# A change to a kernel

A Trainium2 kernel in raw Bass for eight cores. Each change is traced through the code before it is run; then its result is given, and at the end why.

## The inputs

From the reference program:

~~~python
kernel_name = 'mk_seq_postln_d1_jaxref_2048_4ccf0b'
~~~

The reference program's inputs, by name, type and shape, before any split over the cores:

~~~text
L0_attn_hidden_states: float32 [1, 8192, 2048]
L0_attn_wq: float32 [2048, 2048]
L0_attn_bq: float32 [2048]
L0_attn_wk: float32 [2048, 2048]
L0_attn_bk: float32 [2048]
L0_attn_wv: float32 [2048, 2048]
L0_attn_bv: float32 [2048]
L0_attn_wo: float32 [2048, 2048]
L0_attn_bo: float32 [2048]
L0_ffn_w_up: float32 [4096, 2048]
L0_ffn_w_down: float32 [2048, 4096]
~~~

## The kernel

This version passes the check below. Parts that the changes do not touch are left out, as marked.

~~~python
import math
import contextlib
import numpy as np
import concourse.bass as bass
import concourse.mybir as mybir
from concourse.ap import AP
from concourse.bass_utils import run_bass_kernel_spmd
F32 = mybir.dt.float32
BF16 = mybir.dt.bfloat16
F16 = mybir.dt.float16
F8 = mybir.dt.float8e4
AX = mybir.AluOpType
ACT = mybir.ActivationFunctionType
AXL = mybir.AxisListType
S, D, DF = 8192, 2048, 4096
NH, NCORES = 16, 8
T, NT = 1024, 8
NQ = 104
NWIN, QW, KW = 13, 8, 80
GW = NWIN * 128
NCH, NFCH = 16, 32
# ... lines 22 to 26 left out
RND = 12582912.0
# ... lines 28 to 30 left out
NXR = 64
XRW = 1792
NREST = 4 * XRW
OWN0 = 7 * 128
NPAIR = 64
class Sig:
    def __init__(self, sem, name, marks):
        self.sem, self.name, self.n = sem, name, 0
        self.marks, self.seen = marks, {}
    def up(self, inst, key=None, by=1):
        inst.then_inc(self.sem, by)
        self.n += by
        if key is not None:
            self.seen[key] = self.n
        return inst
    def dma(self, inst, key=None):
        return self.up(inst, key, 16)
# ... lines 48 to 64 left out
def _stage(inputs):
# ... lines 66 to 94 left out
    for c in range(NCORES):
# ... lines 96 to 105 left out
        for h in range(NH):
            for i in range(QW):
                for j in range(10 * i, 10 * i + 10):
                    mask[h * QW + i, 0, j] = ISQD
                    slot = (NWIN - 1) * QW + i
                    if slot < nq and q0 + (NWIN - 1) * KW + j < S:
# ... lines 112 to 115 left out
        m["xt_own"] = np.ascontiguousarray(
            own.reshape(NT, 128, NCH, 128).transpose(0, 3, 2, 1)
            .reshape(NT, 128, D))
        m["xr"] = np.ascontiguousarray(
            xr.reshape(4, XRW, NCH, 128).transpose(2, 0, 3, 1)
            .reshape(NXR, 128, XRW))
# ... lines 122 to 137 left out
def build_program(marks):
# ... lines 139 to 144 left out
    xto_d = din("xt_own", [NT, 128, D])
    xr_d = din("xr", [NXR, 128, XRW])
# ... lines 147 to 153 left out
    wup_d = din("wup", [NFCH, 128, D])
    wdn_d = din("wdn", [NFCH, 128, D])
# ... lines 156 to 158 left out
    bo_d = din("bo", [1, D])
# ... lines 160 to 166 left out
    with contextlib.ExitStack() as stk:
        ent = stk.enter_context
        def sig(name):
            s = Sig(ent(nc.semaphore(name)), name, marks)
            sigs.append(s)
            return s
        mem = ent(nc.sbuf_tensor("mem", [128, 53184], F32))
        pb = [ent(nc.psum_tensor(f"pb{i}", [128, 512], F32)) for i in range(8)]
        def at(off, cols, dt=F32):
            n = cols * {F32: 4, BF16: 2, F16: 2, F8: 1}[dt] // 4
            v = mem.ap()[:, off // 4: off // 4 + n]
            return v if dt == F32 else v.bitcast(dt)
        R1, R2, R3, R4, R5, R6 = (106496, 131072, 159744, 186368, 193024,
                                  199680)
        gsb = at(0, NCH * GW)
        wsl = [at(R1 + 8192 * i, D) for i in range(3)]
        raw = [at(R2 + 8192 * i, D) for i in range(3)]
        xpart = at(R6 + 5952, NXR)
        wpart = at(R6 + 6208, NWIN * NCH)
        xqt = at(R3, NCH * NQ)
        qsb = at(R3 + 6656, D)
        bqb = at(R3 + 14848, D)
        gsl = [at(8192 * i, D) for i in range(13)]
        rsl = [at(R3 + 8192 * i, D) for i in range(3)]
        xwt = [at(155648 + 5120 * i, NCH * KW) for i in range(6)] + \
            [at(R1 + 16384, NCH * KW)]
# ... lines 193 to 199 stand in the diff
        abc = at(R5, GW)
        mask = at(R6, 2 * (KW + 1))
        sm = at(R6 + 704, NWIN * (KW + 1))
        diag = at(R4, GW)
        onesb = at(R6 + 4928, 128, BF16)
        hh4 = at(R6 + 5952, 2048, BF16)
        ident = at(R6 + 10048, 128)
        ones = at(R6 + 10560, 128)
        ident16 = at(R6 + 11072, 128, F16)
        bkt = at(R6 + 11328, NH)
        bvt = at(R6 + 11392, NH)
        stats = at(R6 + 11456, 400)
# ... lines 212 to 217 left out
        smax, ssum, sem_, sdinv, sa = (stat(NWIN) for _ in range(5))
        csv = stat(NH)
        xs1, xs2 = stat(NH), stat(NH)
        wtot, wscale, winv, wtmp = (stat(2) for _ in range(4))
        zsq, zvar, zsd, zr, zu, zmx, hk = (stat(NT) for _ in range(7))
        tmp = stat(16)
        ytmp = stat(16)
        ysa, yqa, ysb, yqb = (stat(NT) for _ in range(4))
        o2s = stat(NT)
        negr = stat(1)
        xh = [at((0 if t < 4 else 65536) + t % 4 * 8192, D, BF16)
              for t in range(NT)]
# ... lines 230 to 236 stand in the diff
        q16 = at(114688, D, F16)
        cb = at(118784, 1024)
        sqd = at(186368, D, BF16)
        bh = at(122880, D, BF16)
        bl = at(126976, D, BF16)
        fmh = at(176128, D, BF16)
        fml = at(180224, D, BF16)
        udump = at(190464, D, BF16)
        ddump = at(40960, D, BF16)
        hq = [at(8192 * t, DF, BF16) for t in range(NT)]
        G = [at(65536 + 16384 * i, DF) for i in range(4)]
        upr = [at(155648 + 4096 * i, 2 * D, F8) for i in range(3)]
# ... lines 249 to 251 left out
        rp = [at(184320 + 2048 * i, 512) for i in range(2)]
        HL = 5
        hh = [at(188416 + 2048 * i, 512, BF16) for i in range(HL)]
        hl = [at(188416 + 2048 * i + 1024, 512, BF16) for i in range(HL)]
        dn = [at(65536 + 16384 * i, 8 * D, F8) for i in range(2)]
        yo = [184320, 192512, 155648, 98304, 106496, 114688, 122880, 163840]
        y = [at(o, D) for o in yo]
        mb = at(172032, D)
        ydump = at(180224, D, BF16)
        d_c, d_q, d_bo, d_hh = sig("d_c"), sig("d_q"), sig("d_bo"), sig("d_hh")
        d_bq = sig("d_bq")
        d_wg = [sig(f"d_wg{i}") for i in range(13)]
# ... lines 264 to 276 stand in the diff
        v_y, a_y, p_y = sig("v_y"), sig("a_y"), sig("p_y")
        def bcast_rows(src, n):
            return AP(src.tensor, src.offset, [[0, n], [1, D]])
        slot_sets = {
            "q": [(gsl[i], d_wg[i]) for i in range(13)],
            "k": [(wsl[i], d_ww[i]) for i in range(3)] +
                 [(rsl[i], d_wr[i]) for i in range(3)],
            "v": [(rsl[1], d_wr[1]), (rsl[2], d_wr[2]), (wsl[2], d_ww[2]),
                  (rsl[0], d_wr[0]), (wsl[1], d_ww[1]), (wsl[0], d_ww[0])],
            "o": [(gsl[i], d_wg[i]) for i in range(4, 8)] +
                 [(wsl[i], d_ww[i]) for i in (1, 0, 2)],
        }
# ... lines 289 to 300 left out
        for t in range(2, NT):
            ring("f", t, 4)
            ring("q", t - 2, 2)
        ring("q", NT - 2, 2)
        ring("q", NT - 1, 2)
# ... lines 306 to 323 left out
            if q < 1 or q > 3:
                return []
            a, b = 2 * (q - 1), 2 * (q - 1) + 1
            out = [(a, k) for k in range(9) if k // 2 == s - 2]
            out += [(b, k) for k in range(9) if k == s - 6]
            return out
        def flips_at(m):
            q, s = m // 16, m % 16
            if 1 <= q <= 3 and s in (7, 8):
                return [(2 * (q - 1), 2 * (s - 7) + k) for k in range(2)]
            if 1 <= q <= 3 and s == 15:
                return [(2 * (q - 1) + 1, k) for k in range(2)]
# ... lines 336 to 368 stand in the diff
            [(2, t) for t in range(8)] + [(3, t) for t in range(8)]
        def sync_prog(sp):
            def weight(i):
                src = (wq_d, wk_d, wv_d, wo_d)[i // 16]
                dst, sem = wslot(i)
                sem.dma(sp.dma_start(
                    out=dst[:, :],
                    in_=src[i % 16 * 128:i % 16 * 128 + 128, :]), i)
            d_q.dma(sp.dma_start(out=xqt[:, :], in_=xq_d), "all")
            for i in range(4):
                weight(i)
            d_c.dma(sp.dma_start(out=ident[:, :], in_=ident_d), "id")
            d_c.dma(sp.dma_start(out=bkt[:, :], in_=bk_d))
            d_c.dma(sp.dma_start(out=bvt[:, :], in_=bv_d))
            d_c.dma(sp.dma_start(out=mask[:, :], in_=mask_d), "all")
            for i in range(4, 10):
                weight(i)
            d_bq.dma(sp.dma_start(out=bqb[0:1, :], in_=bq_d), "all")
            for i in range(10, 13):
                weight(i)
            for i in range(13, 16):
                sp.wait_ge(p_at.sem, p_at["w", i - 13])
# ... lines 391 to 393 left out
            sp.wait_ge(p_at.sem, p_at["qt", 3])
            for i in range(19, 22):
                weight(i)
            for i in range(22, 32):
                sp.wait_ge(p_at.sem, p_at["w", i - 6])
                weight(i)
            def keys(w):
                if w >= 7:
                    sp.wait_ge(p_at.sem, p_at["xt", w - 7, 3])
                    sp.wait_ge(v_x.sem, v_x["wr", w - 7])
                else:
                    sp.wait_ge(p_at.sem,
                               p_at["w", (26, 27, 27, 30, 31, 31, 31)[w]])
                k = xtslot(w)
                d_xt[k].dma(sp.dma_start(out=xwt[k][:, :], in_=xwt_d[w]), w)
            for w in range(NWIN):
                keys(w)
            for i, w in ((32, 7), (33, 9), (34, 10), (35, 12)):
                sp.wait_ge(p_at.sem, p_at["xt", w, 3])
                sp.wait_ge(v_x.sem, v_x["wr", w])
                weight(i)
            for i, w in ((36, 11), (37, 12)):
                sp.wait_ge(p_at.sem, p_at["g", w, 3])
                weight(i)
# ... lines 418 to 428 stand in the diff
            sp.wait_ge(v_at.sem, v_at["band"])
            d_bp.dma(sp.dma_start(out=band_park, in_=band[0:NQ, :]), "all")
            for m in range(16):
                sp.wait_ge(a_w.sem, a_w["sgn", 0, 2 * m + 1])
                d_pk[m % 3].dma(sp.dma_start(out=wup_park[m],
                                             in_=uprb[m % 3][:, :]), m)
            for m in range(16, NPAIR):
                sp.wait_ge(p_f.sem, p_f["up", m - 3])
                if m < 19:
                    sp.wait_ge(d_pk[(m - 3) % 3].sem, d_pk[(m - 3) % 3][m - 3])
                sp.wait_ge(d_pk[m % 16 % 3].sem, d_pk[m % 16 % 3][m % 16])
                d_up[m % 3].dma(sp.dma_start(out=uprb[m % 3][:, :],
                                             in_=wup_park[m % 16]), m)
            def own(t):
                d_yi[t].dma(sp.dma_start(
                    out=y[t][:, :], in_=x_own[t * 128:(t + 1) * 128, :]), t)
            sp.wait_ge(p_f.sem, p_f["up", NPAIR - 1])
# ... lines 446 to 457 left out
            sp.wait_ge(d_bp.sem, d_bp["all"])
            d_m.dma(sp.dma_start(out=mb[:, :],
                                 in_=bcast_rows(band_park[NQ - 1:NQ, :], 128)),
                    "all")
            sp.wait_ge(v_y.sem, v_y["m", 6])
            d_m7.dma(sp.dma_start(out=mb[0:NQ, :], in_=band_park))
            d_m7.dma(sp.dma_start(
                out=mb[NQ:128, :],
                in_=bcast_rows(band_park[NQ - 1:NQ, :], 128 - NQ)), "all")
            for t in range(NT):
                sp.wait_ge(v_y.sem, v_y["y", t])
                d_yo.dma(sp.dma_start(out=y_out[t * 128:(t + 1) * 128, :],
                                      in_=y[t][:, :]), t)
            sp.wait_ge(d_yo.sem, d_yo[NT - 1])
        def gpsimd_prog(gp):
            last = {}
            for s in range(NLOAD):
                k = place(s)
                if k in last:
                    sg, key = raw_free(last[k])
# ... lines 478 to 502 stand in the diff
            seen_by = {}
            def claim(b):
                if b in seen_by:
                    s, key = seen_by[b]
                    te.wait_ge(s.sem, s[key])
            te.wait_ge(d_q.sem, d_q["all"])
            for cc in range(NCH):
                wt, sem = wslot(cc)
                te.wait_ge(sem.sem, sem[cc])
                for ns in range(4):
                    mm = te.matmul(
                        pb[ns][0:NQ, :], xqt[:, cc * NQ:(cc + 1) * NQ],
                        wt[:, ns * 512:(ns + 1) * 512],
                        start=(cc == 0), stop=False)
                if cc == NCH - 1:
                    te.wait_ge(v_at.sem, v_at["consts"])
                    te.wait_ge(d_bq.sem, d_bq["all"])
# ... lines 520 to 525 left out
            te.wait_ge(d_c.sem, d_c["all"])
# ... lines 527 to 671 left out
            te.wait_ge(d_bo.sem, d_bo["all"])
            for ns in range(4):
                claim(4 + ns)
                te.matmul(pb[4 + ns][0:NQ, :], ones[0:1, 0:NQ],
                          bob[0:1, ns * 512:(ns + 1) * 512],
# ... lines 677 to 691 left out
            p = p_z
# ... lines 693 to 707 left out
            def meanrow():
                te.wait_ge(a_z.sem, a_z["bf"])
                te.wait_ge(v_z.sem, v_z["bf"])
                for g in range(4):
                    b = bank("m", 0, g)
                    for j in range(4):
                        for ts in range(2):
                            c0 = (4 * g + j) * 128 + NQ
                            mm = te.matmul(
                                pb[b][0:128 - NQ, :],
                                (bh if ts == 0 else bl)[:, c0:c0 + 128 - NQ],
# ... lines 719 to 722 left out
            def hadx(t, g):
                b = bank("f", t, g)
                if g == 0:
                    te.wait_ge(v_z.sem, v_z["xl", t])
                for j in range(4):
                    c0 = (4 * g + j) * 128
                    for src in (xh[t], xl[t]) + ((bh, bl) if t == 7 else ()):
                        mm = te.matmul(
                            pb[b][:, :], src[:, c0:c0 + 128],
                            hh4[:, j * 512:(j + 1) * 512],
                            start=(j == 0 and src is xh[t]),
                            stop=(t == 7 and j == 3 and src is bl))
# ... lines 735 to 766 left out
            te.wait_ge(d_hh.sem, d_hh["all"])
# ... lines 768 to 771 left out
            for t in range(NT):
# ... lines 773 to 776 left out
            flipq(NT - 2)
            wsum(0, 0)
            flipq(NT - 1)
            p = p_f
            def up_proj(m):
# ... lines 782 to 785 left out
                if m < 16:
                    te.wait_ge(a_w.sem, a_w["sgn", 0, 2 * m + 1])
                else:
                    te.wait_ge(d_up[m % 3].sem, d_up[m % 3][m])
                for c in range(2):
                    for cc in range(NCH):
                        c0 = c * D + cc * 128
                        mm = te.matmul(
                            pb[b][:, c * 256:(c + 1) * 256],
                            upr[m % 3][:, c0:c0 + 128],
# ... lines 796 to 799 left out
            def had2(t, g):
# ... lines 801 to 804 left out
                for j in range(4):
                    n, c0 = n0 + j // 2, j % 2 * 256 + t % 2 * 128
                    for ts in range(2):
                        src = (hh if ts == 0 else hl)[n % HL]
                        mm = te.matmul(
                            pb[b][:, :], src[:, c0:c0 + 128],
# ... lines 811 to 835 left out
            for n, (q, t) in enumerate(downs):
# ... lines 837 to 846 left out
                for fc in range(NFCH):
                    if fc % 4 == 0 and t == 0:
                        i = 8 * q + fc // 4
                        te.wait_ge(a_w.sem, a_w["sgn", 1, i])
                    c0 = fc * 512
                    mm = te.matmul(
                        pb[b][:, :], hq[t][:, fc * 128:(fc + 1) * 128],
                        dn[q % 2][:, c0:c0 + 512],
                        start=(fc == 0), stop=(fc == NFCH - 1))
                p_y.up(mm, ("dn", q, t))
                seen_by[b] = (v_y, ("e", q, t))
        def vector_prog(ve):
            v_at.up(ve.memset(ones[:, :], 1.0))
            v_at.up(ve.memset(sm[:, :], 0.0))
            v_at.up(ve.memset(onesb[0:1, :], 1.0))
# ... lines 862 to 871 stand in the diff
                ve.wait_ge(d_xt[k].sem, d_xt[k][w])
                v_x.up(ve.tensor_reduce(
                    wpart[:, w * NCH:(w + 1) * NCH],
                    apx(xwt[k], 0, [[KW, NCH], [1, KW]]), AXL.X,
                    AX.add), ("wr", w))
            add_tiles(0, 17)
            v = v_at
            ve.wait_ge(p_at.sem, p_at["w", 15])
            for ns in range(2):
                c = slice(ns * 512, (ns + 1) * 512)
                v.up(ve.tensor_copy(qsb[0:NQ, c], pb[ns][0:NQ, :]), ("q", ns))
            ve.wait_ge(d_c.sem, d_c["all"])
            v.up(ve.tensor_copy(ident16[:, :], ident[:, :]))
            for k in range(4):
                ve.wait_ge(p_at.sem, p_at["qt", k])
                v.up(ve.tensor_copy(qtt[:, k * 4 * NQ:(k + 1) * 4 * NQ],
                                    pb[4 + k][:, 0:4 * NQ]), ("qt", k))
            for k in range(4):
                ve.wait_ge(p_at.sem, p_at["beta", k])
# ... lines 891 to 895 left out
            def softmax(bi, tiles):
                w0, nb = SBATCH[bi]
                n1 = KW + 1
                full = apx(sm, w0 * n1, [[n1, nb], [1, n1]])
                body = apx(sm, w0 * n1, [[n1, nb], [1, KW]])
                em = apx(sm, w0 * n1 + KW, [[n1, nb]])
                cut = [s[:, w0:w0 + nb] for s in (smax, ssum, sem_, sdinv, sa)]
                ve.wait_ge(v.sem, v.n)
                ve.wait_ge(p_at.sem, p_at["s", w0 + nb - 1])
                n0 = nb - (1 if bi == NB - 1 else 0)
                v.up(ve.tensor_tensor(
                    apx(sm, w0 * n1, [[n1, n0], [1, KW]]),
                    apx(pb[bi % 2].ap(), 0, [[KW, n0], [1, KW]]),
                    apx(mask, 0, [[0, n0], [1, KW]]), AX.mult),
                    ("s", bi) if bi < NB - 1 else None)
                if bi == NB - 1:
                    v.up(ve.tensor_tensor(
                        sm[:, (NWIN - 1) * n1:(NWIN - 1) * n1 + KW],
                        pb[bi % 2][:, (nb - 1) * KW:nb * KW],
                        mask[:, n1:n1 + KW], AX.mult), ("s", bi))
                ve.wait_ge(v.sem, v.n)
                v.up(ve.tensor_reduce(cut[0], full, AXL.X, AX.max))
                ve.wait_ge(v.sem, v.n)
                v.up(ve.tensor_tensor(full, full, apx(smax, w0, [[1, nb], [0, n1]]),
                                      AX.subtract),
                     ("d", bi))
                add_tiles(*tiles)
                ve.wait_ge(a_at.sem, a_at["e", bi])
                v.up(ve.tensor_reduce(cut[1], full, AXL.X, AX.add))
                v.up(ve.tensor_copy(cut[2], em))
                ve.wait_ge(v.sem, v.n)
                v.up(ve.scalar_tensor_tensor(cut[1], cut[2], float(S - n1),
                                             cut[1], AX.mult, AX.add))
                ve.wait_ge(v.sem, v.n)
                v.up(ve.reciprocal(cut[3], cut[1]))
                v.up(ve.tensor_tensor(
                    body, body, apx(sem_, w0, [[1, nb], [0, KW]]),
                    AX.subtract))
                ve.wait_ge(v.sem, v.n)
                v.up(ve.tensor_tensor(cut[4], cut[2], cut[3], AX.mult))
                v.up(ve.tensor_tensor(
# ... lines 937 to 968 stand in the diff
                ve.wait_ge(v.sem, v.n)
                v.up(ve.tensor_tensor(xs1[:, c], xs1[:, c], xs2[:, c],
                                      AX.add))
                ve.wait_ge(v.sem, v.n)
                v.up(ve.tensor_scalar(
                    apx(gsb, 4 * g * GW + (NWIN - 1) * 128 + QW - 1,
                        [[GW, 4], [QW, NH]]),
                    apx(xs1, 4 * g, [[1, 4], [0, NH]]), 1.0 / S, None,
                    AX.mult), ("cs", g))
            ve.wait_ge(v_x.sem, v_x["wr", NWIN - 1])
            v.up(ve.tensor_reduce(
                xs2[:, :], apx(wpart, 0, [[1, NCH], [NCH, NWIN]]), AXL.X,
                AX.add))
            ve.wait_ge(a_at.sem, a_at["g", NWIN - 1, 3])
            colsum(0)
            v.up(ve.tensor_tensor(
                apx(diag, 0, [[128, NWIN], [1, 128]]),
                apx(ident, 0, [[0, NWIN], [1, 128]]),
# ... lines 987 to 993 stand in the diff
                           0.0))
            ve.wait_ge(p_at.sem, p_at["w", 47])
            for b in range(4):
                v.up(ve.tensor_copy(csv[:, 4 * b:4 * b + 4],
                                    apx(pb[b].ap(), NQ - 1, [[NQ, 4]])))
            ve.wait_ge(v.sem, v.n)
            for h in range(NH):
                v.up(ve.scalar_tensor_tensor(
                    apx(ctxt, h * NQ, [[QW, NWIN], [1, QW]]),
                    apx(abc, h * QW, [[128, NWIN], [1, QW]]),
                    csv[:, h:h + 1],
                    apx(pb[h // 4].ap(), h % 4 * NQ, [[QW, NWIN], [1, QW]]),
                    AX.mult, AX.add), ("cx", h) if h < NH - 1 else "cx")
            def low(t):
# ... lines 1008 to 1016 stand in the diff
                c = slice(ns * 512, (ns + 1) * 512)
                v.up(ve.tensor_copy(band[0:NQ, c], pb[4 + ns][0:NQ, :]),
                     "band")
            def recip(v, dst, src, scr):
                ve.wait_ge(v.sem, v.n)
                v.up(ve.reciprocal(dst, src))
                ve.wait_ge(v.sem, v.n)
                v.up(ve.tensor_tensor(scr, src, dst, AX.mult))
                ve.wait_ge(v.sem, v.n)
                v.up(ve.tensor_scalar(scr, scr, -1.0, 2.0, AX.mult, AX.add))
                ve.wait_ge(v.sem, v.n)
                v.up(ve.tensor_tensor(dst, dst, scr, AX.mult))
                ve.wait_ge(v.sem, v.n)
            def wsum(m):
                ve.wait_ge(a_w.sem, a_w["abs", m, 31])
                v_w.up(ve.tensor_reduce(wtot[:, m:m + 1],
                                        wabs[:, 32 * m:32 * m + 32],
                                        AXL.X, AX.add), ("sum", m))
            def wscl(m, b):
                c = slice(m, m + 1)
                ve.wait_ge(p_w.sem, p_w[m])
                v_w.up(ve.tensor_scalar(wscale[:, c], pb[b][:, 0:1], WMEAN,
                                        EPS, AX.mult, AX.max), ("tot", m))
                recip(v_w, winv[:, c], wscale[:, c], wtmp[:, c])
            def wround(m, j):
                s = sgn_slot(m, j)
                k = place(s)
                ve.wait_ge(d_r[k].sem, d_r[k][s])
# ... lines 1045 to 1051 stand in the diff
                c0 = 4 * k * 128
                ve.wait_ge(a_z.sem, a_z["bh", k])
                v.up(ve.scalar_tensor_tensor(
                    apx(bl, c0, [[128, 4], [1, NQ]]),
                    apx(pb[zb["b", 0, k]].ap(), 0, [[NQ, 4], [1, NQ]]), 1.0,
                    apx(bh, c0, [[128, 4], [1, NQ]]),
                    AX.bypass, AX.subtract), ("bl", k))
            ve.wait_ge(v.sem, v.n)
            v.up(ve.tensor_copy(apx(bl, NQ, [[128, NCH], [1, 128 - NQ]]),
                                apx(bl, NQ - 1, [[128, NCH], [0, 128 - NQ]])),
                 "bf")
            for g in range(4):
                c = slice(g * 512, (g + 1) * 512)
                ve.wait_ge(a_z.sem, a_z["mh", g])
# ... lines 1066 to 1073 stand in the diff
                if g == 1:
                    ve.wait_ge(v.sem, v.n)
                one = cb[:, g // 2 * 512:g // 2 * 512 + 512]
                two = pb[zb["f", t, g]][:, :]
                o = (g - 1) * 512
                v.up(ve.tensor_tensor(fc_[:, o:o + 512], one, two, AX.add))
                v.up(ve.tensor_tensor(fc_[:, o + 512:o + 1024], one, two,
                                      AX.subtract), ("bf", t, g))
            def bsum(t):
                ve.wait_ge(v.sem, v.n)
                v.up(ve.tensor_tensor(fb[:, 0:1024], fc_[:, 0:1024],
                                      fc_[:, 1024:2048], AX.add))
                v.up(ve.tensor_tensor(fb[:, 1024:2048], fc_[:, 0:1024],
# ... lines 1087 to 1089 left out
            def peak(t):
                c = slice(t, t + 1)
                ve.wait_ge(v.sem, v.n)
                v.up(ve.tensor_reduce(zmx[:, c], fb[:, :], AXL.X, AX.max,
# ... lines 1094 to 1097 left out
            def quant(t):
# ... lines 1099 to 1108 left out
                if t >= 1:
                    ve.wait_ge(p_z.sem, p_z["xq", t - 1, 1])
# ... lines 1111 to 1115 left out
            for t in range(NT):
                peak(t)
                if t < NT - 1:
# ... lines 1119 to 1126 left out
                if t < NT - 1:
# ... lines 1128 to 1179 left out
            def piece(t, k):
# ... lines 1181 to 1190 left out
                elif k == 1:
                    v_f.up(ve.tensor_tensor(odd, even, odd, AX.subtract))
                elif k == 2:
# ... lines 1194 to 1197 left out
                elif k == 3:
# ... lines 1199 to 1202 left out
                elif k == 4:
                    v_f.up(ve.tensor_reduce(tmp[:, 8:9], TT[:, :], AXL.X,
                                            AX.max, apply_absolute_value=True))
                elif k == 5:
                    v_f.up(ve.tensor_reduce(tmp[:, 9:11], even, AXL.X, AX.max,
                                            apply_absolute_value=True))
                elif k == 6:
                    v_f.up(ve.tensor_reduce(tmp[:, 11:12], tmp[:, 8:11],
                                            AXL.X, AX.max))
                    ve.wait_ge(v_f.sem, v_f.n)
                    v_f.up(ve.tensor_scalar(tmp[:, 12:13], tmp[:, 11:12],
                                            hk[:, c], EPS, AX.mult, AX.max))
                    recip(v_f, tmp[:, 13:14], tmp[:, 12:13], tmp[:, 14:15])
                    v_f.up(ve.tensor_scalar(tmp[:, 15:16], tmp[:, 13:14],
                                            hk[:, c], 127.0, AX.mult,
                                            AX.mult))
                    v_f.up(ve.tensor_scalar(o2s[:, c], tmp[:, 12:13],
# ... lines 1220 to 1225 stand in the diff
                        apx(hq16, 0, [[2048, 2], [1, 1024]]), even,
                        tmp[:, 15:16], RND16, AX.mult, AX.add), ("fin", t))
                else:
                    v_f.up(ve.tensor_scalar(
                        apx(hq16, 1024, [[2048, 2], [1, 1024]]), tt,
                        tmp[:, 15:16], RND16, AX.mult, AX.add), ("q", t))
            v = v_z
            for m in range(NSTEP):
                if m < 14:
                    wround(0, 2 * m + 4)
                    wround(0, 2 * m + 5)
                if m >= 1 and blocks_at(m - 1) and blocks_at(m - 1)[1] >= 4:
# ... lines 1238 to 1304 left out
            for t in range(NT):
# ... lines 1306 to 1310 left out
                if t < 7:
                    ve.wait_ge(d_m.sem, d_m["all"])
# ... lines 1313 to 1315 left out
            ve.wait_ge(d_m7.sem, d_m7["all"])
# ... lines 1317 to 1346 left out
            for t in range(NT):
                if t + 1 < NT:
                    evict(25 + t)
                norm(t)
        def scalar_prog(se):
            a = a_at
            se.wait_ge(p_at.sem, p_at["w", 15])
            for ns in range(2, 4):
                c = slice(ns * 512, (ns + 1) * 512)
                a.up(se.activation(qsb[0:NQ, c], pb[ns][0:NQ, :], ACT.Copy),
                     ("q", ns))
            for h in range(NH):
                for k in range(4):
                    b = (4 + h * 4 + k) % 8
                    se.wait_ge(p_at.sem, p_at["gq", h, k] if k < 3
                               else p_at["w", 16 + h])
                    a.up(se.activation(
# ... lines 1364 to 1366 left out
                        ACT.Copy), ("gq", h, k))
# ... lines 1368 to 1372 left out
            def probs(bi):
# ... lines 1374 to 1376 left out
                se.wait_ge(p_at.sem, p_at["ET", bi])
                a.up(se.activation(ets[0:KW, w0 * 128:(w0 + nb) * 128],
                                   pb[2 + bi % 2][0:KW, 0:nb * 128],
                                   ACT.Copy), ("ET", bi))
            def turn(w):
                for k in range(4):
                    se.wait_ge(p_at.sem, p_at["xt", w, k])
                    a.up(se.activation(
                        xws[w % 2][0:KW, k * 512:(k + 1) * 512],
                        pb[4 + k][0:KW, :], ACT.Copy), ("xt", w, k))
            def mix(w):
                for k in range(4):
                    se.wait_ge(p_at.sem, p_at["g", w, k])
                    a.up(se.activation(
# ... lines 1391 to 1398 stand in the diff
                probs(bi)
                for w in range(w0, w0 + nb):
                    if 2 <= w + 1 < NWIN:
                        turn(w + 1)
# ... lines 1403 to 1408 stand in the diff
                n = 512 if i < 3 else 128
                se.wait_ge(p_at.sem, p_at["a", i])
                a.up(se.activation(abc[:, i * 512:i * 512 + n],
                                   pb[4 + i][:, 0:n], ACT.Copy,
                                   scale=float(S)), ("a", i))
            def wabsum(m, k):
                s = abs_slot(m, k)
# ... lines 1416 to 1428 stand in the diff
                k = place(sgn_slot(m, j))
                se.wait_ge(v_w.sem, v_w["rnd", m, j])
                if m == 0:
                    c0, dst = j % 2 * D, upr[j // 2 % 3]
                    if j // 2 >= 3 and j % 2 == 0:
                        o = j // 2 - 3
                        se.wait_ge(d_pk[o % 3].sem, d_pk[o % 3][o])
                        se.wait_ge(p_f.sem, p_f["up", o])
                else:
# ... lines 1438 to 1444 stand in the diff
            wabsum(0, 0)
            wabsum(0, 1)
            for h in range(NH):
                se.wait_ge(v_at.sem, v_at["cx", h] if h < NH - 1
                           else v_at["cx"])
# ... lines 1450 to 1467 stand in the diff
                    apx(bh, 4 * k * 128, [[128, 4], [1, NQ]]),
                    apx(pb[zb["b", 0, k]].ap(), 0, [[NQ, 4], [1, NQ]]),
                    ACT.Copy), ("bh", k))
            se.wait_ge(a.sem, a.n)
# ... lines 1472 to 1486 stand in the diff
                    se.wait_ge(v_z.sem, v_z["bf", t - 1, 3])
                a.up(se.activation(cb[:, g * 256:g * 256 + 512],
                                   pb[zb["f", t, g]][:, :], ACT.Copy),
                     ("f", t, g))
            def square(t):
                se.wait_ge(v_z.sem, v_z["fb", t])
                if t >= 1:
                    se.wait_ge(a.sem, a.seen["sq", t - 1])
                a.up(se.activation(sqd[:, :], fb[:, :], ACT.Square,
                                   accum_out=zsq[:, t:t + 1]), ("sq", t))
            def root(t):
                se.wait_ge(v_z.sem, v_z["var", t])
                a.up(se.activation(zsd[:, t:t + 1], zvar[:, t:t + 1],
                                   ACT.Sqrt), ("sd", t))
            def ints(t):
                for k in range(2):
                    se.wait_ge(p_z.sem, p_z["xq", t, k])
                    a.up(se.activation(
                        apx(xq[t // 2], 8 * k * 256 + t % 2 * 128,
                            [[256, 8], [1, 128]]),
                        apx(pb[zb["q", t, k]].ap().bitcast(F16), 0,
                            [[128, 8], [1, 128]]),
                        ACT.Copy, bias=-RND16), ("xq", t, k))
            block(0, 0)
# ... lines 1511 to 1524 stand in the diff
            ints(NT - 1)
            wsign(0, 2)
            wsign(0, 3)
            def relu(m):
                se.wait_ge(p_f.sem, p_f["up", m])
                if m >= 2:
                    se.wait_ge(v_f.sem, v_f["lo", m - 2])
                    se.wait_ge(a_f.sem, a_f.seen["sq", m - 2])
                a_f.up(se.activation(rp[m % 2][:, :], pb[m % 3][:, :],
                                     ACT.Relu), ("r", m))
                se.wait_ge(a_f.sem, a_f.n)
                a_f.up(se.activation(rp[m % 2][:, :], rp[m % 2][:, :],
                                     ACT.Square), ("sq", m))
            def keep(t, g):
# ... lines 1539 to 1541 left out
                a_f.up(se.activation(G[t % 4][:, g * 512:(g + 1) * 512],
                                     pb[hb[t, g]][:, :], ACT.Copy),
                       ("g", t, g))
            def ints2(t, k, b):
                se.wait_ge(p_f.sem, p_f["t", t, k])
                a_f.up(se.activation(hq[t][:, k * 1024:(k + 1) * 1024],
                                     pb[b].ap().bitcast(F16), ACT.Copy,
                                     bias=-RND16), ("hqk", t, k))
            for m in range(NSTEP):
# ... lines 1551 to 1559 left out
                if 16 <= m < 48:
                    wabsum(1, m - 16)
# ... lines 1562 to 1572 left out
            def sums(t, lo, hi, s, qq, key):
                se.wait_ge(a.sem, a.n)
                a.up(se.activation(ydump[:, lo:hi], y[t][:, lo:hi],
                                   ACT.Identity, accum_out=s[:, t:t + 1]))
                se.wait_ge(a.sem, a.n)
                a.up(se.activation(ydump[:, lo:hi], y[t][:, lo:hi],
                                   ACT.Square, accum_out=qq[:, t:t + 1]),
                     (key, t))
            for t in range(NT):
# ... lines 1582 to 1586 left out
            for t in range(NT):
# ... lines 1588 to 1609 left out
~~~

## The check

Each version is built for the chip and then run in the instruction-level simulator with its race detector on. The run must end, and the outputs must be finite and agree with the reference within bounds. A version can fail by a data race, a semaphore race, a deadlock, NaN or inf, wrong values, a read of memory that it has not written, or a refusal by the build. The simulator fills memory that was never written with NaN and refuses most reads of bytes that still belong to an earlier tile.

## Change 1, to the kernel above

~~~diff
--- before.py
+++ after.py
@@ -193,7 +193,7 @@
         xws = wsl[0:2]
         ctxt = at(R3, NCH * NQ)
         band = at(R3 + 6656, D)
-        bob = at(R3 + 14848, D)
+        bob = at(24576, D)
         qtt = at(R4, NH * NQ)
         ets = at(R4, GW)
         beta = at(R5, GW)
@@ -230,7 +230,8 @@
         xl = [at((0 if t < 4 else 65536) + t % 4 * 8192 + 4096, D, BF16)
               for t in range(NT)]
         early = [at(8192 * i, D) for i in range(4)]
-        ring7 = early + [raw[1], raw[2], raw[0]]
+        slots = early + [raw[1], raw[2], raw[0]] + \
+            [at(49152, D), at(57344, D), at(167936, D)]
         xq = [at(32768 + 8192 * q, NCH * 256, BF16) for q in range(4)]
         fb = at(98304, D)
         fc_ = at(106496, D)
@@ -264,13 +265,14 @@
         d_ww = [sig(f"d_ww{i}") for i in range(3)]
         d_wr = [sig(f"d_wr{i}") for i in range(3)]
         d_xt = [sig(f"d_xt{i}") for i in range(7)]
-        d_r = [sig(f"d_r{i}") for i in range(7)]
+        d_r = [sig(f"d_r{i}") for i in range(10)]
         d_bp = sig("d_bp")
         d_pk = [sig(f"d_pk{i}") for i in range(3)]
         d_up = [sig(f"d_up{i}") for i in range(3)]
         d_yi = [sig(f"d_yi{i}") for i in range(NT)]
         d_m, d_m7, d_yo = sig("d_m"), sig("d_m7"), sig("d_yo")
         v_x, v_at, a_at, p_at = sig("v_x"), sig("v_at"), sig("a_at"), sig("p_at")
+        a_x = sig("a_x")
         v_w, a_w, p_w = sig("v_w"), sig("a_w"), sig("p_w")
         v_z, a_z, p_z = sig("v_z"), sig("a_z"), sig("p_z")
         v_f, a_f, p_f = sig("v_f"), sig("a_f"), sig("p_f")
@@ -336,33 +338,41 @@
             if 2 <= q <= 4 and s == 0:
                 return [(2 * (q - 2) + 1, 2 + k) for k in range(2)]
             return []
-        NLOAD, KEEP0, KEEP1, PRE = 190, 7, 3, 4
+        KEEP0, KEEP1, PRE = 8, 3, 2
+        UP0 = 72 + 32 - KEEP0
+        SUM1 = UP0 + 32
+        DN0 = SUM1 + 32 - KEEP1
+        NLOAD = DN0 + 32
+        ON_ACT = (31, 33, 34, 39, 42, 45, 48, 51, 54, 56, 58, 60, 62)
         def raw_free(s):
             if s < 64:
-                return v_x, ("x", s)
+                return a_x if s in ON_ACT else v_x, ("x", s)
             if s < 64 + PRE:
                 return a_w, ("abs", 0, s - 64)
             if s < 72 + PRE:
                 return v_z, ("xl", s - 64 - PRE)
-            if s < 97:
+            if s < UP0:
                 return a_w, ("abs", 0, s - 72)
-            if s < 129:
-                return a_w, ("sgn", 0, s - 97)
-            if s < 158:
-                return a_w, ("abs", 1, s - 129)
-            return a_w, ("sgn", 1, s - 158)
+            if s < SUM1:
+                return a_w, ("sgn", 0, s - UP0)
+            if s < DN0:
+                return a_w, ("abs", 1, s - SUM1)
+            return a_w, ("sgn", 1, s - DN0)
         def abs_slot(m, k):
             if m == 0:
                 return 64 + k if k < PRE else 72 + k
-            return 129 + k
+            return SUM1 + k
         def sgn_slot(m, c):
-            return (97 if m == 0 else 158) + c
+            return (UP0 if m == 0 else DN0) + c
         def place(s):
-            if s < 97:
+            if s < 72 + PRE:
                 return 4 + (s - 1) % 3
-            if s < 129:
-                return (s - 97) % 7
-            return 4 + (s - 129) % 3
+            if s < UP0:
+                return (5, 6, 4, 7, 8, 5, 6, 4, 9, 7, 8, 5, 6, 4, 9, 7, 8,
+                        5, 6, 4, 9, 5)[s - 72 - PRE]
+            if s < SUM1:
+                return (0, 1, 2, 3, 6, 4, 9, 5)[(s - UP0) % 8]
+            return 4 + (s - SUM1) % 3
         downs = [(0, t) for t in range(3)] + [(1, t) for t in range(3)] + \
             [(0, 3), (0, 4), (1, 3), (1, 4)] + \
             [(0, t) for t in range(5, 8)] + [(1, t) for t in range(5, 8)] + \
@@ -418,11 +428,11 @@
             for i in range(38, 48):
                 sp.wait_ge(p_at.sem, p_at["w", i - 6])
                 weight(i)
+                if i == 42:
+                    d_bo.dma(sp.dma_start(out=bob[0:1, :], in_=bo_d), "all")
             for i in range(48, 54):
                 sp.wait_ge(p_at.sem, p_at["w", i - 10])
                 weight(i)
-            sp.wait_ge(p_at.sem, p_at["w", 45])
-            d_bo.dma(sp.dma_start(out=bob[0:1, :], in_=bo_d), "all")
             for i in range(54, 64):
                 sp.wait_ge(p_at.sem, p_at["w", i - 7])
                 weight(i)
@@ -478,25 +488,29 @@
                     gp.wait_ge(sg.sem, sg[key])
                 elif k < 4:
                     gp.wait_ge(p_z.sem, p_z["f", k, 3])
+                elif k < 9:
+                    gp.wait_ge(p_at.sem, p_at["w", 50 + k])
+                else:
+                    gp.wait_ge(d_bp.sem, d_bp["all"])
                 if s == 64 + PRE:
                     gp.wait_ge(v_at.sem, v_at["cs", 3])
                     d_hh.dma(gp.dma_start(out=hh4[:, :], in_=hh4_d), "all")
                 last[k] = s
-                dst = ring7[k][:, :]
+                dst = slots[k][:, :]
                 if s < 64:
-                    dst, src = ring7[k][:, 0:XRW], xr_d[s]
+                    dst, src = slots[k][:, 0:XRW], xr_d[s]
                 elif s < 64 + PRE:
                     src = wup_d[(s - 64 + KEEP0) % 32]
                 elif s < 72 + PRE:
                     src = xto_d[s - 64 - PRE]
-                elif s < 104:
+                elif s < UP0 + KEEP0:
                     src = wup_d[(s - 72 + KEEP0) % 32]
-                elif s < 129:
-                    src = wup_d[s - 97]
-                elif s < 161:
-                    src = wdn_d[(s - 129 + KEEP1) % 32]
+                elif s < SUM1:
+                    src = wup_d[s - UP0]
+                elif s < DN0 + KEEP1:
+                    src = wdn_d[(s - SUM1 + KEEP1) % 32]
                 else:
-                    src = wdn_d[s - 158]
+                    src = wdn_d[s - DN0]
                 d_r[k].dma(gp.dma_start(out=dst, in_=src), s)
         def tensor_prog(te):
             p = p_at
@@ -862,10 +876,12 @@
             v_at.up(ve.memset(negr[:, :], -RND), "consts")
             def add_tiles(lo, hi):
                 for j in range(lo, hi):
+                    if j in ON_ACT:
+                        continue
                     k = place(j)
                     ve.wait_ge(d_r[k].sem, d_r[k][j])
                     v_x.up(ve.tensor_reduce(
-                        xpart[:, j:j + 1], ring7[k][:, 0:XRW], AXL.X,
+                        xpart[:, j:j + 1], slots[k][:, 0:XRW], AXL.X,
                         AX.add), ("x", j))
             def add_window(w):
                 k = xtslot(w)
@@ -937,32 +953,34 @@
                     body, body, apx(sdinv, w0, [[1, nb], [0, KW]]),
                     AX.mult), ("E", bi))
             add_tiles(17, 29)
+            for w in range(3):
+                add_window(w)
+            add_tiles(29, 31)
             ve.wait_ge(p_at.sem, p_at["w", 31])
             v.up(ve.memset(ets[64:128, :], 0.0), "ets")
-            for w in range(3):
-                add_window(w)
-                add_tiles(29 + w, 30 + w)
             softmax(0, (32, 33))
             for w in range(3, 6):
                 add_window(w)
-                add_tiles(30 + w, min(35, 31 + w))
-            softmax(1, (35, 36))
-            add_tiles(36, 40)
+            add_tiles(35, 36)
+            softmax(1, (36, 37))
+            add_tiles(37, 44)
             for w in range(6, 9):
                 add_window(w)
-            softmax(2, (40, 41))
-            add_tiles(41, 46)
+            softmax(2, (44, 45))
+            add_tiles(46, 53)
             for w in range(9, 11):
                 add_window(w)
-            softmax(3, (46, 47))
-            add_tiles(47, 52)
+            softmax(3, (53, 54))
+            add_tiles(55, 58)
             for w in range(11, NWIN):
                 add_window(w)
-            softmax(4, (52, 53))
-            add_tiles(53, 59)
+            softmax(4, (59, 60))
+            add_tiles(61, NXR)
             def colsum(g):
                 c = slice(4 * g, 4 * g + 4)
-                ve.wait_ge(v_x.sem, v_x["x", 16 * g + 15])
+                ve.wait_ge(v_x.sem, v_x["x", (15, 30, 47, 63)[g]])
+                if g >= 1:
+                    ve.wait_ge(a_x.sem, a_x["x", (31, 45, 62)[g - 1]])
                 v.up(ve.tensor_reduce(
                     xs1[:, c], apx(xpart, 16 * g, [[4, 4], [1, 4]]), AXL.X,
                     AX.add))
@@ -987,7 +1005,6 @@
                 apx(sa, 0, [[1, NWIN], [0, 128]]), AX.mult), "dg")
             colsum(1)
             colsum(2)
-            add_tiles(59, NXR)
             colsum(3)
             ve.wait_ge(a_at.sem, a_at["a", 3])
             v.up(ve.memset(apx(abc, (NWIN - 1) * 128 + QW - 1, [[QW, NH]]),
@@ -1008,9 +1025,9 @@
                 k = place(64 + PRE + t)
                 ve.wait_ge(a_z.sem, a_z["xh", t])
                 v_z.up(ve.scalar_tensor_tensor(
-                    xl[t][:, :], ring7[k][:, :], 1.0, xh[t][:, :],
+                    xl[t][:, :], slots[k][:, :], 1.0, xh[t][:, :],
                     AX.bypass, AX.subtract), ("xl", t))
-            for t in range(6):
+            for t in range(NT):
                 low(t)
             ve.wait_ge(p_at.sem, p_at["w", 63])
             for ns in range(4):
@@ -1045,7 +1062,7 @@
                 if m == 0 and j < KEEP0:
                     ve.wait_ge(a_w.sem, a_w["abs", 0, 32 - KEEP0 + j])
                 v_w.up(ve.tensor_scalar(
-                    ring7[k][:, :], ring7[k][:, :], winv[:, m:m + 1], RND,
+                    slots[k][:, :], slots[k][:, :], winv[:, m:m + 1], RND,
                     AX.mult, AX.add), ("rnd", m, j))
             v = v_z
             for k in range(4):
@@ -1066,8 +1083,6 @@
                 v.up(ve.scalar_tensor_tensor(
                     fml[0:1, c], pb[zb["m", 0, g]][0:1, :], 1.0,
                     fmh[0:1, c], AX.bypass, AX.subtract), ("ml", g))
-            for t in range(6, NT):
-                low(t)
             def bfly(t, g):
                 ve.wait_ge(a_z.sem, a_z["f", t, g - 1])
                 ve.wait_ge(p_z.sem, p_z["f", t, g])
@@ -1220,6 +1235,8 @@
                                             zsd[:, c], 1.0 / 127.0, AX.mult,
                                             AX.mult))
                 elif k == 7:
+                    if t == 0:
+                        ve.wait_ge(a_w.sem, a_w["sgn", 0, 31])
                     if t >= 1:
                         ve.wait_ge(p_f.sem, p_f["t", t - 1, 3])
                     v_f.up(ve.tensor_scalar(
@@ -1391,8 +1408,17 @@
                         apx(gsb, 4 * k * GW + w * 128, [[GW, 4], [1, 128]]),
                         apx(pb[4 + k].ap(), 0, [[128, 4], [1, 128]]),
                         ACT.Copy), ("g", w, k))
+            def xsum(j):
+                k = place(j)
+                se.wait_ge(d_r[k].sem, d_r[k][j])
+                a_x.up(se.activation(
+                    slots[k][:, 0:XRW], slots[k][:, 0:XRW], ACT.Identity,
+                    accum_out=xpart[:, j:j + 1]), ("x", j))
             turn(0)
+            xsum(31)
             turn(1)
+            xsum(33)
+            xsum(34)
             exps(0)
             for bi in range(NB):
                 w0, nb = SBATCH[bi]
@@ -1403,6 +1429,8 @@
                     mix(w)
                     if w == 0:
                         exps(1)
+                    if w < 10:
+                        xsum(ON_ACT[3 + w])
                 if bi + 2 < NB:
                     exps(bi + 2)
             for i in range(4):
@@ -1416,13 +1444,13 @@
                 slot = place(s)
                 kept = 32 - (KEEP0, KEEP1)[m]
                 se.wait_ge(d_r[slot].sem, d_r[slot][s])
-                out = ring7[slot] if k < kept else (udump, ddump)[m]
+                out = slots[slot] if k < kept else (udump, ddump)[m]
                 if m == 1 and k == kept:
                     se.wait_ge(p_f.sem, p_f["up", 31])
                 if k > kept:
                     se.wait_ge(a_w.sem, a_w.n)
                 a_w.up(se.activation(
-                    out[:, :], ring7[slot][:, :], ACT.Abs,
+                    out[:, :], slots[slot][:, :], ACT.Abs,
                     accum_out=wabs[:, 32 * m + k:32 * m + k + 1]),
                     ("abs", m, k))
             def wsign(m, j):
@@ -1438,7 +1466,7 @@
                     c0, dst = j % 8 * D, dn[j // 8 % 2]
                     if j % 8 == 0 and j >= 16:
                         se.wait_ge(p_y.sem, p_y["dn", j // 8 - 2, 7])
-                a_w.up(se.activation(dst[:, c0:c0 + D], ring7[k][:, :],
+                a_w.up(se.activation(dst[:, c0:c0 + D], slots[k][:, :],
                                      ACT.Sign, bias=negr[:, :],
                                      saturate=False),
                        ("sgn", m, j))
@@ -1450,18 +1478,18 @@
                 c = slice(h * NQ, (h + 1) * NQ)
                 a.up(se.activation(ctxt[:, c], ctxt[:, c], ACT.Identity,
                                    bias=bvt[:, h:h + 1]), ("cx", h))
-            wabsum(0, 2)
-            wabsum(0, 3)
             a = a_z
             def high(t):
                 k = place(64 + PRE + t)
                 se.wait_ge(d_r[k].sem, d_r[k][64 + PRE + t])
-                if t == 0:
-                    se.wait_ge(p_at.sem, p_at["w", 47])
-                a.up(se.activation(xh[t][:, :], ring7[k][:, :], ACT.Copy),
+                if t in (0, 3):
+                    se.wait_ge(p_at.sem, p_at["w", 47 if t == 0 else 48])
+                a.up(se.activation(xh[t][:, :], slots[k][:, :], ACT.Copy),
                      ("xh", t))
-            for t in range(6):
+            for t in range(NT):
                 high(t)
+            for k in range(2, 5):
+                wabsum(0, k)
             for k in range(4):
                 se.wait_ge(p_z.sem, p_z["b", k])
                 a.up(se.activation(
@@ -1472,15 +1500,14 @@
             a.up(se.activation(apx(bh, NQ, [[128, NCH], [1, 128 - NQ]]),
                                apx(bh, NQ - 1, [[128, NCH], [0, 128 - NQ]]),
                                ACT.Copy), "bf")
-            high(6)
+            wabsum(0, 5)
             for g in range(4):
                 c = slice(g * 512, (g + 1) * 512)
                 se.wait_ge(p_z.sem, p_z["m", g])
                 a.up(se.activation(fmh[0:1, c], pb[zb["m", 0, g]][0:1, :],
                                    ACT.Copy), ("mh", g))
-            high(7)
-            wabsum(0, 4)
-            wabsum(0, 5)
+            wabsum(0, 6)
+            wabsum(0, 7)
             def block(t, g):
                 se.wait_ge(p_z.sem, p_z["f", t, g])
                 if t >= 1 and g == 0:
@@ -1511,14 +1538,15 @@
             block(0, 2)
             for t in range(NT):
                 square(t)
+                wabsum(0, 8 + 3 * t)
                 if t < NT - 1:
                     block(t + 1, 0)
                     block(t + 1, 2)
                 root(t)
                 if t >= 1:
                     ints(t - 1)
-                for k in range(6 + 4 * t, min(32, 10 + 4 * t)):
-                    wabsum(0, k)
+                wabsum(0, 9 + 3 * t)
+                wabsum(0, 10 + 3 * t)
             se.wait_ge(d_bp.sem, d_bp["all"])
             wsign(0, 0)
             wsign(0, 1)
~~~

### Trace

1. Hunks, in order:
   - `bob` moves to byte 24576.
   - `ring7` becomes `slots`, adding buffers at 49152, 57344 and 167936. `d_r` grows to 10 and `a_x` is new.
   - `KEEP0`, `PRE`, `NLOAD`, `raw_free`, `abs_slot`, `sgn_slot` and `place` are renumbered, and `ON_ACT` is new.
   - In sync, the `d_bo` load goes after weight 42.
   - In gpsimd, first-use waits gain `elif k < 9` and `else`, and the source indices are renumbered.
   - In vector, `add_tiles` skips `ON_ACT`, its ranges are reordered, `colsum` waits on `v_x` and `a_x`, `low` covers all NT together, and `piece` k=7 gains a wait on `sgn`.
   - In scalar, `xsum` is new, and `wabsum` and `high` are reordered.

2. Renumbering. UP0 = 72+32-8 = 96, SUM1 = 128, DN0 = 128+32-3 = 157, NLOAD = 189. Kept up tiles: `abs_slot(0, 24..31)` = 96..103 = `sgn_slot(0, 0..7)`. Sources for 72+24 = 96 to 103 are (s-64)%32 = 0..7, which match. `wup_d[s - UP0]` at s=104 gives 8. For down, abs k=29 is s=157 with (157-128+3)%32 = 0, matching sgn c=0. The `place` list must cover s = 74..95, 22 entries; it holds 17+5 = 22. The numbering closes.

3. Tile coverage. DVE takes 0..30, 32, 35, 36, 37, 38, 40, 41, 43, 44, 46, 47, 49, 50, 52, 53, 55, 57, 59, 61 and 63. ACT takes 31, 33, 34 and then `ON_ACT[3..12]` = 39..62 for w = 0..9, which is all 13. `colsum` waits: g=1 needs 30 on DVE and 31 on ACT; g=2 needs 47 and 45; g=3 needs 63 and 62. All match.

4. Coverage of `wabsum(0, k)`: 0, 1; 2..4; 5; 6, 7; then 8+3t, 9+3t, 10+3t for t=0..7, reaching 31. Complete and ascending.

5. Buffers of the new slots. Slot 7 is `gsl[6]` and slot 8 is `gsl[7]`. The "o" set has 7 places, so `gsl[6]` holds weights 50 and 57, and `gsl[7]` holds 51 and 58. The new wait `p_at["w", 50 + k]` gives 57 for k=7 and 58 for k=8, right for those two. Slot 9 is 167936..176128; `band` is 166400..174592, and the wait on `d_bp["all"]` follows its park. Slots 7 and 8 also share bytes with `xq[2]` and `xq[3]` (49152..65536). Their last loads are s=89 and 90, abs k=17 and 18, issued on ACT at t=3; the first write of `xq[2]` is `ints(4)` at t=5 on ACT, behind `square(5)`, which waits for `("sq", 4)`, issued after both. No clash appears.

6. Does the new `elif k < 9` touch any other k? The chain reads: `if k in last:` wait on the previous user; `elif k < 4:` wait on `p_z["f", k, 3]`; `elif k < 9: gp.wait_ge(p_at.sem, p_at["w", 50 + k])`; else wait on `d_bp`. `last = {}` is printed just before the loop. At s=0, `place(0)` = 4 + (-1)%3 = 4+2 = 6. Slot 6 is not in `last`, is not below 4, and is below 9. So GpSimd waits for `p_at["w", 56]` before its very first load. Likewise s=1 (k=4) would wait for w 54 and s=2 (k=5) for w 55. In the old chain, k of 4, 5 or 6 met no branch and loaded at once.

7. Can `p_at["w", 56]` be reached without load 0? Weight 56 belongs to the output projection. The sync queue must bring it, and its program runs in order: weights up to 31, then `keys(w)` for w = 0..12. At w=7, `keys` executes `sp.wait_ge(v_x.sem, v_x["wr", w - 7])`, that is `v_x["wr", 0]`. Weight 56 comes later, in `for i in range(54, 64)`.

8. Who makes `v_x["wr", 0]`? It comes from `add_window(0)` on DVE, after `add_tiles(17, 29)`. Ahead of both, after its memsets, DVE runs `add_tiles(0, 17)`. Its first trip has j=0, not in `ON_ACT`, k=6: `ve.wait_ge(d_r[k].sem, d_r[k][j])` needs `d_r[6]` at 16. Only `d_r[k].dma(gp.dma_start(...), s)` raises it, and that is the load GpSimd has not issued. `v_x` rises only from DVE in the printed code, so no other increment meets the sync wait.

9. Could the tensor queue pass w 56 on its own? Its q loop waits for each weight's DMA, and later weights also take their semaphores from `wslot`. The lines of the output loop are left out, but `ctxt` comes from DVE after `add_tiles(0, 17)`, and `qsb` columns 0..1023 are copied by DVE after the same call. The PE therefore lacks inputs long before w 56. The cycle is: GpSimd waits for PE w 56; the PE waits for DVE results and for sync's weight; sync waits for DVE `wr 0`; DVE waits for GpSimd load 0.

10. Does anything fail before the stop? The moved `bob` load sits after weight 42, beyond `keys(7)`, so it is never issued. `xsum(31)` follows `turn(0)` on ACT and waits for a load that never comes. The prefix that does run (weights 0..31 at most, early key windows, q projection, DVE memsets) is unchanged. No race or stale read arises there.

11. Remaining place: `bob` at 24576 lies in `gsl[3]`, bytes inside `gsb`. Its order against readers of `gsb` rests on `p_at["w", 36]`, and the PE lines are left out. It is unreachable here anyway.

12. Weighing: the renumbering, coverage and bytes of the new slots close. The first-use wait meant for slots 7 and 8 also catches 4, 5 and 6, and it closes a wait cycle at load 0 on every schedule. The forecast is a deadlock near the start, with DVE stopped on `d_r[6]` and GpSimd on `p_at["w", 56]`.

Verdict before the run: it deadlocks (chance of passing: 3 in 100).

### Result

The version deadlocked.

~~~text
DeadlockException: Deadlock detected!
simulate(): machine quiescent with 5 timeline(s) still parked — deadlock:
  Core 0: DVE waits for PL, PL waits for PE, PE waits for DVE.
  Core 0: DVE is stuck at I-7332 (EventSemaphore, just before kernel.py:883): d_r6 (Sem137) is 0 and must be >= 16. PL I-418 (DMACopy, kernel.py:514) would add 16, but comes 1 instruction after I-417, where PL is stuck; 52 more instructions would add to it.
  Core 0: PL is stuck at I-417 (EventSemaphore, just before kernel.py:514): p_at (Sem162) is 16 and must be >= 239. PE I-891 (Matmult, kernel.py:547) would add 1, but comes 4 instructions after I-887, where PE is stuck; 229 more instructions would add to it.
  Core 0: PE is stuck at I-887 (EventSemaphore, just before kernel.py:547): v_at (Sem160) is 4 and must be >= 5. DVE I-7367 (TensorCopy, kernel.py:898) would add 1, but comes 35 instructions after I-7332, where DVE is stuck; 101 more instructions would add to it.
  Core 0: ACT is stuck at I-9179 (EventSemaphore, just before kernel.py:1380): p_at (Sem162) is 16 and must be >= 25. PE I-891 (Matmult, kernel.py:547) would add 1, but comes 4 instructions after I-887, where PE is stuck; 229 more instructions would add to it.
  Core 0: SP is stuck at I-74 (EventSemaphore, just before kernel.py:384): p_at (Sem162) is 16 and must be >= 20. PE I-891 (Matmult, kernel.py:547) would add 1, but comes 4 instructions after I-887, where PE is stuck; 229 more instructions would add to it.
~~~

## Trying a fix

Step 6 found it: PL's unmet p_at >= 239 is `p_at["w", 50 + k]` for load 0, k=6, so d_r6 stays 0 below DVE's 16. Repair both branches: w 57 and 58 guard only slots 7 and 8, `d_bp` only slot 9; slots 4 to 6 start freely.

~~~diff
--- before.py
+++ after.py
@@ -489,7 +489,7 @@
                 elif k < 4:
                     gp.wait_ge(p_z.sem, p_z["f", k, 3])
-                elif k < 9:
+                elif k in (7, 8):
                     gp.wait_ge(p_at.sem, p_at["w", 50 + k])
-                else:
+                elif k == 9:
                     gp.wait_ge(d_bp.sem, d_bp["all"])
                 if s == 64 + PRE:
~~~

Loads 0 to 2 now issue at once, as before the change, so the cycle opens. Slot 7 is first loaded at s=77, slot 8 at 78 and slot 9 at 82, each behind its own wait. The interleaved tile sums on DVE and ACT show no new cycle. The risk lies in what the deadlock hid: `bob` inside `gsb`, and slot 9 or the kept slots against buffers in left-out lines. A pass is the likelier outcome. Chance of passing: 79 in 100.

The patched version failed with a data race.

~~~text
RaceCondition: Single-core race (core 0)
WRITE(mem) without proper synchronization with prior op READ(mem) which is PE instruction #1370, but this WRITE is only synchronized with PE instructions through #1334. The current op is SDMA packets on SWDGE queue 0 (qPoolDynamic) engines 0,1,2,3,4,5,6,7,8,9,10,11,12,13,14,15 (#83 on engine 0).
Prior Instruction I-2500 :  PE Matmult out=[dt.float32@pb4_set+312:[[512, 128], [1, 104]]] in=[dt.float32@mem_set+52432:[[53184, 104], [1, 104]], dt.float32@mem_set+41984:[[53184, 104], [1, 128]]] start_tensor_calc=True stop_tensor_calc=True is_transpose=True tile_size=(128, 128) tile_position=(0, 0)  update:S[p_z]++1
[cut]
~~~

### A second try, on top of the first

The first fault is gone; it hid a second one. The race names PE I-2500, which transposes with `ident` (element 52432, byte 209728) and reads `mem` from element 41984, byte 167936. That byte is column 384 of `band`, which starts at 166400, and also the first byte of slot 9. The write is an SWDGE DMA, so the GpSimd load into slot 9, s=82. `d_bp["all"]` tells only that the park has read `band`; the PE transposes behind `p_z["b", k]` read it too and nothing holds the load for them. The slot added at 167936 brought this in. The load must wait for the last of them, `p_z["b", 3]`, and keep the park wait. Those transposes likely need only `band`, `ident` and banks that ACT and DVE drain without load 82, so no cycle should arise.

~~~diff
--- before.py
+++ after.py
@@ -493,4 +493,5 @@
                 elif k == 9:
                     gp.wait_ge(d_bp.sem, d_bp["all"])
+                    gp.wait_ge(p_z.sem, p_z["b", 3])
                 if s == 64 + PRE:
                     gp.wait_ge(v_at.sem, v_at["cs", 3])
~~~

The count of `p_z["b", 3]` covers the four transpose groups, so both kinds of reader of `band` are done before slot 9 is written. ACT reaches its `bh` copies after `wabsum(0, 4)`, whose load is s=76, so they need nothing from load 82 or later. What remains is a third fault later on, in the kept up tiles or where slots 7 to 9 meet buffers of left-out lines; the check stopped before those. Chance of passing: 80 in 100.

The patched version passed the check.

The run confirms both waits: the cycle is gone and load 82 no longer races with the PE's reads of `band`; it was not run on a chip. The patch cures the faults and keeps the ten slots. Load 82 and the loads queued behind it now also wait for the transposes. The first try let `d_bp` alone guard slot 9, which was not enough. "likely need only `band`" guessed at left-out PE lines.

## Why change 1 failed

The first rule is the code's own wait chain: a first-use wait is met before the first load of every place that its branch catches. Before the change places 4, 5 and 6 matched no branch, so their first loads were issued at once, and no wait ahead of those loads depended on the output projection. A chip would hang as well: these are the program's own semaphore waits, and the Trainium skill's page Debugging Trainium Hangs lists an unsatisfiable set of them as a cause.

The second rule is that a buffer may be overwritten only after all its readers, and a count raised by one reader says nothing of reads on another engine that it has not waited for. `d_bp` counts the park DMA's reads of `band`; the PE's reads are counted by `p_z`. Before the change no ring buffer lay on `band`, so no ring load needed either wait. The first fault hid the second because load 82 was never issued.

The trace in hindsight. The forecast was right, and step 6 decided it with the true cause.

Step 5, "No clash appears": false for place 9. Its first load, s=82, waits for `d_bp` only. The waits of the earlier loads reach ACT no further than `("abs", 0, 4)`, which ACT issues before its `p_z["b", k]` waits, so they do not order the PE's reads of `band`. The first try's run showed the race, and the patched version adds the missing wait. Step 12 repeats the error where it says that the bytes of the new slots close.

Step 9, "sync waits for DVE `wr 0`": SP stops earlier, at `p_at["qt", 3]`, p_at 20. The PE's block is v_at 5, not a weight.

Step 10, "early key windows": none is loaded, and weights stop at 18. ACT stops at p_at 25, before `xsum(31)`.

To carry over. When a first-use branch is added for new ring places, evaluate it for every old place that previously fell through, starting with load 0. When a new place overlays a buffer, list all its readers, compute as well as DMA, and add a first-use wait for each one that no earlier wait already orders before the load.
